# A change to a kernel

A Trainium2 kernel in raw Bass for eight cores. Each change is traced through the code before it is run; then its result is given, and at the end why.

## The inputs

From the reference program:

~~~python
kernel_name = 'mk_macaron_d1_jaxref_4096_70c49c'
~~~

The reference program's inputs, by name, type and shape, before any split over the cores:

~~~text
L0_attn_x: float32 [2, 4096, 4096]
L0_attn_Wq: float32 [4096, 4096]
L0_attn_Wk: float32 [128, 4096]
L0_attn_Wv: float32 [128, 4096]
L0_attn_Wo: float32 [4096, 4096]
L0_ffn_W_base: float32 [4096, 4096]
L0_ffn_b_base: float32 [4096]
L0_ffn_W_router: float32 [8, 4096]
L0_ffn_A: float32 [8, 16, 4096]
L0_ffn_B: float32 [8, 4096, 16]
~~~

## The kernel

This version passes the check below. Parts that the changes do not touch are left out, as marked.

~~~python
import numpy as np
import concourse.bass as bass
import concourse.mybir as mybir
from concourse.bass_utils import run_bass_kernel_spmd
from contextlib import ExitStack
F32 = mybir.dt.float32
BF16 = mybir.dt.bfloat16
AX = mybir.AxisListType
ALU = mybir.AluOpType
ACT = mybir.ActivationFunctionType
D = 4096
NC = 32
H = 32
DH = 128
OWN = 1024
EXT = 1536
NKC = EXT // 128
SCALE = 1.0 / float(np.sqrt(128.0))
EPS = 1e-5
AW = 56784
def resh(ap, shape):
    names = [chr(97 + i) for i in range(len(shape))]
    return ap.rearrange("p (" + " ".join(names) + ") -> p " + " ".join(names),
                        **{n: s for n, s in zip(names, shape)})
class Region:
    def __init__(self, t, off, words):
        self.t, self.off, self.end = t, off, off + words
    def f32(self, words, shape=None):
        o = self.off
        self.off += words
        assert self.off <= self.end, (self.off, self.end)
        ap = self.t[:, o:o + words]
        return resh(ap, shape) if shape else ap
    def bf16(self, n, shape=None):
        ap = self.f32((n + 1) // 2).bitcast(BF16)
        return resh(ap, shape) if shape else ap
    def sub(self, words):
        o = self.off
        self.off += words
        assert self.off <= self.end, (self.off, self.end)
        return Region(self.t, o, words)
    def again(self):
        return Region(self.t, self.off, self.end - self.off)
def program(T):
    nc = bass.Bass("TRN2", target_bir_lowering=False, dynamic_dma_scratch_size=2048)
    dt = lambda n, s, d=F32, k="ExternalInput": nc.dram_tensor(n, s, d, kind=k).ap()
# ... lines 47 to 56 left out
    bb_h = dt("bb", [128, NC])
    cos_h = dt("cosx", [3, 128, 512])
    sin_h = dt("sinx", [3, 128, 512])
    a01_h = dt("a01", [128, 16])
    vm_h = dt("vm", [128, NKC])
# ... lines 62 to 66 left out
    E = ctx.enter_context
    arena = E(nc.sbuf_tensor("arena", [128, AW], F32))
    PS = E(nc.psum_tensor("PS", [128, 4096], F32))
# ... lines 70 to 74 left out
    XCR = [root.sub(8192) for _ in range(3)]
    OR = root.sub(16384)
    WR = [root.sub(2048) for _ in range(3)]
    SGR = root.sub(4096)
    KVR = root.sub(4096)
    xc = [r.again().bf16(NC * 512, (NC, 512)) for r in XCR]
    wring = [r.bf16(NC * 128, (NC, 128)) for r in WR]
    stg_r = SGR.again()
    stg = [stg_r.f32(2048) for _ in range(2)]
    idb = cst.bf16(128)
    onesb = cst.bf16(128)
# ... lines 86 to 110 left out
    o1 = OR.again()
    ring_r = o1.sub(4736)
    ring4 = [ring_r.again().f32(4096)[:, k * 1024:(k + 1) * 1024] for k in range(4)]
    ring4 += [KVR.again().f32(4096)[:, k * 1024:(k + 1) * 1024] for k in range(4)]
    f_ar = ring_r.bf16(NC * 136, (NC, 136))
    xnt = [ring_r.bf16(D)]
    f1 = dict(ar=f_ar, acc1=o1.f32(1536), acc2=o1.f32(1536))
    bbr = o1.sub(2048)
    f1["bb"] = bbr.again().bf16(D)
    csr = [bbr.f32(512) for _ in range(4)]
    hwr = o1.sub(768)
    f1["hw"] = hwr.bf16(EXT)
    tpr = o1.sub(2048)
    xnt.append(tpr.again().bf16(D))
    tabh = [tpr.f32(512) for _ in range(2)]
    f1["tmp"] = [tpr.f32(512) for _ in range(2)]
    xsr = o1.sub(2048)
    f1["xs"] = [xsr.f32(512) for _ in range(4)]
    sqr = o1.sub(1024)
    f1["sqs"] = [sqr.again().f32(1024)[:, k * 512:(k + 1) * 512] for k in range(2)]
    vTb = [sqr.bf16(512) for _ in range(2)]
    OT = OR.again().bf16(2 * H * 512, (2, H, 512))
    x1r = XCR[1].again()
    f2 = dict(ar=x1r.bf16(NC * 136, (NC, 136)), bb=x1r.bf16(D),
              xs=[x1r.f32(512) for _ in range(4)], tmp=[x1r.f32(512) for _ in range(2)],
              hw=x1r.bf16(OWN))
    kv2 = KVR.again()
    f2.update(acc1=kv2.f32(1024), acc2=kv2.f32(1024), sqs=[kv2.f32(512) for _ in range(2)],
              rh=kv2.f32(1024))
    FF = {"f1": f1, "wo": f2, "f2": f2}
    kvr = KVR.again()
    krb = kvr.bf16(EXT)
    vext = kvr.bf16(NKC * 130, (NKC, 130))
    tab = [[kvr.f32(512) for _ in range(2)] for _ in range(2)]
    tab = {0: tab[0], 1: tab[1], 2: tabh}
    att = XCR[2].again()
    sgb = [att.bf16(3072) for _ in range(2)]
    rt1 = [att.f32(512) for _ in range(2)]
    rt2 = [att.f32(512) for _ in range(2)]
    qrb = [att.bf16(512) for _ in range(2)]
    utm = [att.f32(128) for _ in range(4)]
    obf = [att.bf16(128) for _ in range(8)]
    usm = [att.f32(16) for _ in range(2)]
    x2v = XCR[2].again().f32(8192)
    xbuf = [KVR.again().f32(4096), x2v[:, 0:4096], x2v[:, 4096:8192], SGR.again().f32(4096)]
    up0 = XCR[0].again().f32(8192)
    x2s = [up0[:, 4096 + k * 1024:4096 + (k + 1) * 1024] for k in range(4)]
    x2s += [x2v[:, k * 1024:(k + 1) * 1024] for k in range(8)]
    upo = OR.again().f32(8192)
    x2s += [upo[:, k * 1024:(k + 1) * 1024] for k in range(8)]
    xc3 = [xc[0], xc[2]]
    NAMES = ["cst", "setup", "cast", "rcopy", "pcopy", "hwcopy", "acczero",
             "moments", "sqrt", "normed", "turned", "mturn", "dmul", "hwt", "evac", "acc",
             "mlow", "mrcol", "mhwt", "mk", "mout", "mstat",
             "sq", "meanback", "varback", "ln", "rs1", "tables", "kvhalf", "krope", "vmul", "vdone",
             "mkv", "mvt", "c1v", "c1p", "mq", "rope", "qshift", "qmul", "qadd", "msc", "sig", "mav", "comb", "mtr", "ocopy",
             "c2v", "c2p"]
    NAMES += ["stg%d" % k for k in range(2)] + ["xa%d" % k for k in range(4)] + ["xb%d" % k for k in range(4)]
    NAMES += ["xs%d" % k for k in range(4)] + ["st%d" % k for k in range(4)]
    NAMES += ["rg%d" % k for k in range(8)] + ["ry%d" % k for k in range(20)] + ["cs%d" % k for k in range(2)]
    S = {n: E(nc.semaphore("s_" + n)) for n in NAMES}
    C = {n: 0 for n in NAMES}
    def up(name, key, by=1):
        C[name] += by
        T[name, key] = C[name]
        return S[name], by
    def at(name, key):
        return S[name], T.get((name, key), 1)
    TK, TV, TQ, TO, TF = 32, 33, 34, 66, 98
    halves = [(0, 0), (0, 1), (1, 0), (1, 1), ("wa", 0), ("wa", 1), (2, 0), (2, 1), ("bs", 0), ("bs", 1)]
    halves += [(k, hf) for k in range(3, TO + 7) for hf in range(2)] + [("wa2", 0), ("wa2", 1)]
    halves += [(TO + 7, 0), (TO + 7, 1), ("bs2", 0), ("bs2", 1)]
    halves += [(k, hf) for k in range(TO + 8, TF + 32) for hf in range(2)]
    HALF = {key: m for m, key in enumerate(halves)}
    def half_src(key):
        k, hf = key
        cols = slice(hf * 2048, (hf + 1) * 2048)
        if k in ("wa", "wa2"):
            return wa_h[:, cols]
        if k in ("bs", "bs2"):
            return bs_h[:, cols]
        if k < TK:
            return wb_h[k][:, cols]
        if k == TK:
            return wk_h[:, cols]
        if k == TV:
            return wv_h[:, cols]
        if k < TO:
            return wq_h[k - TQ][:, cols]
        if k < TF:
            return wo_h[k - TO][:, cols]
        return wb_h[k - TF][:, cols]
    def half_dst(key):
        k, hf = key
        ch = slice(hf * 16, (hf + 1) * 16)
        if k == "wa":
            return f1["ar"][:, ch, 0:128]
        if k == "wa2":
            return f2["ar"][:, ch, 0:128]
        if k == "bs":
            return resh(f1["bb"], (NC, 128))[:, ch, :]
        if k == "bs2":
            return resh(f2["bb"], (NC, 128))[:, ch, :]
        return wring[k % 3][:, ch, :]
# ... lines 215 to 222 left out
    EV = [("f1",) + p for p in order1] + [("wo",) + p for p in ordero] + [("f2",) + p for p in order2]
    EN = {key: n for n, key in enumerate(EV)}
    MM = [("f1",) + p for p in order1] + [("wo",) + p for p in ordero] + [("f2",) + p for p in prods2]
    MN = {key: n for n, key in enumerate(MM)}
    def bank_of(key):
        base = {"f1": 0, "wo": 96, "f2": 96}[key[0]]
        return (MN[key] - base) % 4
    def before_in_bank(key):
        n = MN[key] - 4
        return MM[n] if n >= 0 and (key[0] != "wo" or n >= 96) else None
    tile_last = {}
    for of in range(32):
        tile_last[of] = ("mk", ("f1", of, 2 if of < 29 else 1))
        tile_last[TO + of] = ("mout", ("wo", of, 1))
        tile_last[TF + of] = ("mk", ("f2", of, 1))
    tile_last[TK] = ("mkv", (1, 0))
    tile_last[TV] = ("mkv", (1, 1))
    for h in range(H):
        tile_last[TQ + h] = ("mq", 2 * h + 1)
    xslot = [0, 1, 2, 0, 1, 2, 0, 1, 2, 0, 3, 0]
    x1_seq = [(t, c) for t in (2, 0, 1) for c in range(0, NC, 2)]
    x1_slot = [n % 8 if n < 32 else n % 4 for n in range(48)]
    x1_after, nx = [], 8
    for n in range(48):
        x1_after.append([])
        while nx < 48 and nx - (8 if nx < 36 else 4) <= n:
            x1_after[n].append(nx)
            nx += 1
    x1_of = {}
    for n, (t, c) in enumerate(x1_seq):
        x1_of[(t, c)] = x1_of[(t, c + 1)] = n
    c1 = lambda n: "c1p" if n % 4 == 3 else "c1v"
    MB = {2: (6, 4), 0: (7, 5), 1: (6, 4)}
    x2_seq = [(t, c) for t in range(2) for c in range(0, NC, 2)]
    x2_slot = [n if n < 12 else 12 + (n - 12) % 8 for n in range(32)]
    x2_after, nx = [], 20
    for n in range(32):
# ... lines 260 to 264 left out
    for n, (t, c) in enumerate(x2_seq):
        x2_of[(t, c)] = x2_of[(t, c + 1)] = n
    c2 = lambda n: "c2p" if n % 4 == 3 else "c2v"
    MB2 = {0: (6, 4), 1: (7, 5)}
    NU = 2 * H
    SC_AT = [19, 21, 23, 25, 27, 29]
    SB = [(2,), (3,), (4,), (5,), (0, 1), (6, 7)]
    AV_AT = {14: 0, 16: 1}
    kv_bank = {2: (0, 1), 0: (2, 3), 1: (4, 5)}
    def ext_slot(e):
        return 8 + e if e < 2 else (e - 2 if e < 10 else e)
    def s_col(j, p):
        if 2 <= j <= 5:
            return (j - 2) * 512 + p * 128
        if j < 2:
            return 2048 + j * 256 + p * 128
        return 2560 + (j - 6) * 256 + (p - 2) * 128
    def sc_bank(u, k):
        return 2 + (6 * u + k) % 3
    def sync(sy):
        sy.dma_start(out=eyef, in_=eye_h).then_inc(*up("cst", 0, 16))
        sy.dma_start(out=bh, in_=bb_h).then_inc(*up("cst", 1, 16))
        sy.dma_start(out=vmf, in_=vm_h).then_inc(*up("cst", 2, 16))
        sy.dma_start(out=a01, in_=a01_h).then_inc(*up("cst", 3, 16))
        sy.dma_start(out=rst, in_=wr_h).then_inc(*up("cst", 4, 16))
        def half(*key):
            m = HALF[key]
            if m >= 2:
                sy.wait_ge(*at("cast", m - 2))
            if m in (10, 11):
                sy.wait_ge(*at("normed", 10))
            sy.dma_start(out=stg[m % 2], in_=half_src(key)).then_inc(*up("stg%d" % (m % 2), m, 16))
        def tile(k):
            half(k, 0)
            half(k, 1)
        def piece(i):
            k = xslot[i]
            if i == 10:
                sy.wait_ge(*at("cast", HALF[("bs", 1)]))
            earlier = [j for j in range(i) if xslot[j] == k]
            if earlier:
                sy.wait_ge(*at("normed", earlier[-1]))
            sy.dma_start(out=xbuf[k][:, 0:2048], in_=xp_h[i][:, 0:2048]).then_inc(*up("xa%d" % k, i, 16))
            sy.dma_start(out=xbuf[k][:, 2048:4096], in_=xp_h[i][:, 2048:4096]).then_inc(*up("xb%d" % k, i, 16))
        def residual(n):
            if n >= len(EV):
                return
            stage, of, t = EV[n]
            k = n % 4
            if stage == "wo" and n - 96 < 4:
                sy.wait_ge(*at("mq", NU - 1))
            elif n >= 4:
                sy.wait_ge(*at("st%d" % k, n - 4))
                before, before_of, _ = EV[n - 4]
                if before != "f2":
                    sy.wait_ge(*at("sq", n - 4))
                    if before_of < 29:
                        sy.wait_ge(*at("acc", ("a1", n - 4)))
            if stage == "f2":
                m = EN["wo", of, t]
                sy.wait_ge(*at("st%d" % (m % 4), m))
            src = {"f1": xr_h, "wo": x1h, "f2": x2h}[stage]
            sy.dma_start(out=FF[stage]["xs"][k], in_=src[t, of]).then_inc(*up("xs%d" % k, n, 16))
        def x1_load(n):
            t, c = x1_seq[n]
            k = x1_slot[n]
            earlier = [j for j in range(n) if x1_slot[j] == k]
            if earlier:
                sy.wait_ge(*at(c1(earlier[-1]), earlier[-1]))
            for of in (c, c + 1):
                m = EN["f1", of, t]
# ... lines 336 to 340 left out
            sy.dma_start(out=resh(ring4[k], (2, 512)), in_=x1h[t, c:c + 2].rearrange("c p n -> p c n")
                         ).then_inc(*up("rg%d" % k, n, 16))
        def x1_loads_behind(first, count):
            for n in range(first, first + count):
                for m in x1_after[n]:
                    x1_load(m)
# ... lines 347 to 362 left out
                residual(i - 5)
        for n in range(7, 10):
            residual(n)
        tile(3)
        for n in range(10, 13):
            residual(n)
        tile(4)
        tile(5)
        n = 13
        for of in range(3, 29):
            if of + 3 < 32:
                tile(of + 3)
            for t in range(3):
                residual(n)
                n += 1
                if of == 25:
                    for m in ((0, 1, 2, 3), (4, 5), (6, 7))[t]:
                        x1_load(m)
        def residual1(n):
            if n < 96:
                residual(n)
        tile(TK)
        residual1(91)
        residual1(92)
        residual1(93)
        x1_loads_behind(0, 2)
        residual1(94)
        x1_loads_behind(2, 5)
        residual1(95)
        x1_loads_behind(7, 5)
        x1_loads_behind(12, 4)
        tile(TV)
        x1_loads_behind(16, 5)
        tile(TQ)
        x1_loads_behind(21, 5)
        tile(TQ + 1)
        x1_loads_behind(26, 3)
        def table(t, j, earlier):
            sy.wait_ge(*at("mk", ("f1", 31, 1)))
            if earlier is not None:
                sy.wait_ge(*at("tables", (earlier, 1)))
            sy.dma_start(out=csr[2 * j], in_=cos_h[t]).then_inc(*up("cs%d" % j, (t, 0), 16))
            sy.dma_start(out=csr[2 * j + 1], in_=sin_h[t]).then_inc(*up("cs%d" % j, (t, 1), 16))
        table(2, 0, None)
        x1_loads_behind(29, 3)
        x1_loads_behind(32, 4)
        x1_loads_behind(36, 3)
        table(0, 1, None)
        x1_loads_behind(39, 4)
        x1_loads_behind(43, 5)
        table(1, 0, 2)
        for u in range(NU - 1):
            half(TQ + 2 + u // 2, u % 2)
        half(TO + 1, 1)
        tile(TO + 2)
        tile(TO + 3)
        for n in range(96, 101):
            residual(n)
        def x2_load(n):
            t, c = x2_seq[n]
            k = x2_slot[n]
            if n >= 20:
                sy.wait_ge(*at(c2(n - 8), n - 8))
            for of in (c, c + 1):
                m = EN["wo", of, t]
                sy.wait_ge(*at("st%d" % (m % 4), m))
            if n < 12:
                sy.wait_ge(*at("mtr", NU - 1))
                sy.wait_ge(*at("ocopy", NU - 1))
                sy.wait_ge(*at("comb", (NU - 1, 3)))
                sy.wait_ge(*at("qadd", NU - 1))
                sy.wait_ge(*at("mq", NU - 1))
            else:
                sy.wait_ge(*at("mout", ("wo", 31, 0)))
            sy.dma_start(out=resh(x2s[k], (2, 512)), in_=x2h[t, c:c + 2].rearrange("c p n -> p c n")
                         ).then_inc(*up("ry%d" % k, n, 16))
        def x2_loads_behind(first, count):
            for n in range(first, first + count):
                for m in x2_after[n]:
                    x2_load(m)
        def residualo(n):
            if n < 160:
                residual(n)
        n = 101
        for of in range(1, 29):
            if of > 1 and of not in (4, 5):
                tile(TO + of + 3)
            if of == 4:
# ... lines 451 to 504 left out
    def gpsimd(q):
# ... lines 506 to 508 left out
        def store(stage, of, t, sums=True):
            n = EN[stage, of, t]
            f = FF[stage]
            xs = f["xs"][n % 4]
            dst = {"f1": x1h, "wo": x2h, "f2": out_h}[stage]
            q.wait_ge(*at("evac", n))
            q.dma_start(out=dst[t, of], in_=xs).then_inc(*up("st%d" % (n % 4), n, 16))
            if sums:
                a1 = f["acc1"][:, tk(t)]
                a2 = f["acc2"][:, tk(t)]
                if (stage, t) in last_sum:
                    q.wait_ge(*at("acc", ("a2", last_sum[stage, t])))
                q.tensor_tensor(a1, a1, xs, ALU.add).then_inc(*up("acc", ("a1", n)))
                q.wait_ge(*at("sq", n))
                q.tensor_tensor(a2, a2, f["sqs"][n % 2], ALU.add).then_inc(*up("acc", ("a2", n)))
                last_sum[stage, t] = n
        for t in range(3):
            for of in range(3):
                store("f1", of, t)
        for of in range(3, 29):
            for t in range(3):
                store("f1", of, t)
        def center1(first, count):
            for n in range(first, first + count):
                if n % 4 == 3:
                    t, c = x1_seq[n]
                    q.wait_ge(*at("rg%d" % x1_slot[n], n))
                    q.wait_ge(*at("meanback", ("f1", t)))
                    q.wait_ge(*at("mk", ("f1", 31, t)))
                    q.tensor_tensor(xc[t][:, c:c + 2, :], resh(ring4[x1_slot[n]], (2, 512)),
                                    f1["acc1"][:, tk(t)].unsqueeze(1).broadcast_to([128, 2, 512]),
                                    ALU.subtract).then_inc(*up("c1p", n))
        store("f1", 29, 2, False)
        store("f1", 30, 2, False)
        store("f1", 31, 2, False)
        center1(0, 2)
        store("f1", 29, 0, False)
        center1(2, 5)
        store("f1", 30, 0, False)
        center1(7, 5)
        store("f1", 31, 0, False)
        center1(12, 4)
        store("f1", 29, 1, False)
        center1(16, 5)
        store("f1", 30, 1, False)
        center1(21, 5)
        store("f1", 31, 1, False)
        center1(26, 22)
        for u in range(NU):
            q.wait_ge(*at("qshift", u))
            if u == 0:
                q.wait_ge(*at("tables", (1, 1)))
            q.tensor_tensor(rt2[u % 2], rt2[u % 2], tab[u % 2][1], ALU.mult).then_inc(*up("qmul", u))
            q.wait_ge(*at("qmul", u))
            q.wait_ge(*at("rope", u))
            if u >= 2:
                q.wait_ge(*at("sig", (u - 2, 5)))
            q.tensor_tensor(qrb[u % 2], rt1[u % 2], rt2[u % 2], ALU.add).then_inc(*up("qadd", u))
        q.wait_ge(*at("acczero", "wo"))
        q.drain()
        store("wo", 0, 0)
        store("wo", 0, 1)
        for of in range(1, 29):
            for t in range(2):
                store("wo", of, t)
        def center2(first, count):
            for n in range(first, first + count):
                if n % 4 == 3:
                    t, c = x2_seq[n]
                    q.wait_ge(*at("ry%d" % x2_slot[n], n))
                    q.wait_ge(*at("meanback", ("wo", t)))
                    if n >= 8:
# ... lines 581 to 587 left out
                                    ALU.subtract).then_inc(*up("c2p", n))
        store("wo", 29, 0, False)
        store("wo", 30, 0, False)
        store("wo", 31, 0, False)
        center2(0, 3)
        store("wo", 29, 1, False)
        center2(3, 5)
        store("wo", 30, 1, False)
        center2(8, 5)
        store("wo", 31, 1, False)
        center2(13, 19)
        for of, t in order2:
            store("f2", of, t, False)
        for n in range(220, 224):
            q.wait_ge(*at("st%d" % (n % 4), n))
    def scalar(a):
        def cast(*key, parts=1, behind=None):
            m = HALF[key]
            k, hf = key
            if behind is not None:
                a.wait_ge(*behind)
            a.wait_ge(*at("stg%d" % (m % 2), m))
            if not isinstance(k, str) and k >= 3 and hf == 0:
                a.wait_ge(*at(*tile_last[k - 3]))
            src, dst = resh(stg[m % 2], (16, 128)), half_dst(key)
            n = 16 // parts
            for j in range(parts - 1):
                a.activation(dst[:, j * n:(j + 1) * n, :], src[:, j * n:(j + 1) * n, :], ACT.Copy)
            a.activation(dst[:, 16 - n:16, :], src[:, 16 - n:16, :], ACT.Copy).then_inc(*up("cast", m))
        def tile(k, parts=1):
            cast(k, 0, parts=parts)
            cast(k, 1, parts=parts)
        def deviation(i):
            a.wait_ge(*at("moments", i))
            a.activation(std[i % 2], meanvar[i % 2][:, 1:2], ACT.Sqrt, bias=eps4, scale=4.0).then_inc(*up("sqrt", i))
        def turned(i):
            t, p = i // 4, i % 4
            for g in range(4):
                a.wait_ge(*at("mturn", (i, g)))
                a.activation(xc[t][:, 8 * g:8 * g + 8, p * 128:(p + 1) * 128],
                             resh(bankh(6 + g % 2)[:, 0:1024], (8, 128)), ACT.Copy).then_inc(*up("turned", (i, g)))
        def gate(stage, t):
            if stage == "f2":
                a.wait_ge(*at("mrcol", t))
                if t > 0:
                    a.wait_ge(*at("hwt", (stage, t - 1)))
                a.activation(rcol, bank(6)[:, 0:4], ACT.Copy).then_inc(*up("rcopy", t))
            a.wait_ge(*at("dmul", (stage, t)))
            a.activation(p1, dm, ACT.Sigmoid, scale=2.0)
            a.activation(p2, dm, ACT.Sigmoid, scale=-2.0).then_inc(*up("pcopy", (stage, t)))
        def hwcopy(stage, t):
            a.wait_ge(*at("mhwt", (stage, t)))
            a.activation(FF[stage]["hw"][:, tk(t)], bankh(4)[:, 0:512], ACT.Copy).then_inc(*up("hwcopy", (stage, t)))
        def sq(stage, of, t):
            n = EN[stage, of, t]
            f = FF[stage]
            a.wait_ge(*at("evac", n))
            if stage == "wo" and n - 96 < 2:
                a.wait_ge(*at("acczero", "wo"))
            elif n >= 2:
                a.wait_ge(*at("acc", ("a2", n - 2)))
            a.activation(f["sqs"][n % 2], f["xs"][n % 4], ACT.Square).then_inc(*up("sq", n))
        def late(stage, of, t):
            n = EN[stage, of, t]
            f = FF[stage]
            s = f["sqs"][n % 2].bitcast(BF16)
            a.wait_ge(*at("evac", n))
            ps, po, pt = EV[n - 2]
            if po < 29:
                a.wait_ge(*at("acc", ("a2", n - 2)))
            else:
                a.wait_ge(*at("mstat", (ps, pt, po - 29)))
            a.activation(s[:, 0:512], f["xs"][n % 4], ACT.Copy)
            a.activation(s[:, 512:1024], f["xs"][n % 4], ACT.Square).then_inc(*up("sq", n))
        def stat(stage, t, mb):
            f = FF[stage]
            a.wait_ge(*at("mstat", (stage, t, 2)))
            a.activation(f["acc1"][:, tk(t)], bank(mb), ACT.Copy)
            a.activation(f["acc2"][:, tk(t)], bank(mb), ACT.Square).then_inc(*up("meanback", (stage, t)))
        for i in range(3):
            deviation(i)
            turned(i)
        cast(0, 0)
        deviation(3)
        turned(3)
        cast(0, 1)
        tile(1)
        a.wait_ge(*at("cst", 4))
        a.activation(f1["ar"][:, :, 128:136], resh(rst, (NC, 8)), ACT.Copy)
        cast("wa", 0)
        cast("wa", 1)
        tile(2)
        gate("f1", 0)
        hwcopy("f1", 0)
        for i in range(4, 8):
            deviation(i)
            turned(i)
        cast("bs", 0)
        cast("bs", 1)
        for of in range(3):
            sq("f1", of, 0)
        deviation(8)
        gate("f1", 1)
        hwcopy("f1", 1)
        for of in range(3):
            deviation(9 + of)
            turned(8 + of)
            sq("f1", of, 1)
        turned(11)
        tile(3)
        gate("f1", 2)
        hwcopy("f1", 2)
        for of in range(3):
            sq("f1", of, 2)
        tile(4)
        for of in range(3, 29):
            tile(of + 2)
            for t in range(3):
                sq("f1", of, t)
        tile(31)
        late("f1", 29, 2)
        late("f1", 30, 2)
        late("f1", 31, 2)
        stat("f1", 2, 6)
        late("f1", 29, 0)
        late("f1", 30, 0)
        late("f1", 31, 0)
        stat("f1", 0, 7)
        late("f1", 29, 1)
        tile(TK)
        late("f1", 30, 1)
        tile(TV)
        late("f1", 31, 1)
        tile(TQ)
        def rs1(t):
            a2 = f1["acc2"][:, tk(t)]
            a.wait_ge(*at("varback", ("f1", t)))
            a.activation(a2, a2, ACT.Ln, bias=eps1, scale=1.0).then_inc(*up("ln", ("f1", t)))
            a.wait_ge(*at("ln", ("f1", t)))
            a.activation(a2, a2, ACT.Exp, scale=-0.5).then_inc(*up("rs1", t))
        stat("f1", 1, 6)
        rs1(2)
        rs1(0)
        tile(TQ + 1)
        rs1(1)
        def ocopy(u):
            a.wait_ge(*at("mtr", u))
            if u == 0:
                a.wait_ge(*at("vdone", 1))
                for of, t in ((31, 0), (31, 2), (31, 1), (30, 1), (29, 1)):
                    n = EN["f1", of, t]
                    a.wait_ge(*at("st%d" % (n % 4), n))
                a.wait_ge(*at("c1p", 47))
            a.activation(OT[:, u % 2, u // 2, :], bankh(7)[:, 0:512], ACT.Copy).then_inc(*up("ocopy", u))
        def sigmoid(u, k):
            a.wait_ge(*at("msc", (u, k)))
            if u >= 2:
                a.wait_ge(*at("mav", (u - 2, 3)))
            a.activation(sgb[u % 2][:, k * 512:(k + 1) * 512], bank(sc_bank(u, k)), ACT.Sigmoid,
                         scale=SCALE).then_inc(*up("sig", (u, k)))
        def qshift(u):
            a.wait_ge(*at("rope", u))
            if u >= 2:
                a.wait_ge(*at("qadd", u - 2))
            a.activation(rt2[u % 2][0:64], bank(u % 2)[64:128], ACT.Copy)
            a.activation(rt2[u % 2][64:128], bank(u % 2)[0:64], ACT.Copy).then_inc(*up("qshift", u))
        for u in range(NU):
            qshift(u)
            if u < NU - 1:
                cast(TQ + 2 + u // 2, u % 2, parts=2)
            else:
                cast(TO + 1, 1, parts=2)
            if u >= 2:
                ocopy(u - 2)
# ... lines 762 to 767 left out
        for of in range(1, 29):
# ... lines 769 to 773 left out
            for t in range(2):
# ... lines 775 to 778 left out
                if of in (4, 5) and t == 0:
                    name = "wa2" if of == 4 else "bs2"
                    cast(name, 0)
                    cast(name, 1)
        tile(TO + 31)
        late("wo", 29, 0)
# ... lines 785 to 793 left out
        def rs2(t):
            rh = f2["rh"][:, tk(t)]
            a.wait_ge(*at("varback", ("wo", t)))
            a.activation(rh, f2["acc2"][:, tk(t)], ACT.Ln, bias=eps4, scale=4.0).then_inc(*up("ln", ("wo", t)))
            a.wait_ge(*at("ln", ("wo", t)))
            a.activation(rh, rh, ACT.Exp, scale=-0.5).then_inc(*up("rs1", ("wo", t)))
        stat("wo", 1, 7)
        rs2(0)
# ... lines 802 to 813 left out
    def vector(v):
# ... lines 815 to 822 left out
        v.drain()
        v.tensor_scalar(bh, bh, 0.5, None, ALU.mult)
        v.memset(f1["acc1"], 0.0)
        v.memset(f1["acc2"], 0.0).then_inc(*up("acczero", "f1"))
        def normalise(i):
            j, k = i % 2, xslot[i]
            x = xbuf[k]
            for g in range(8):
                if g == 0:
                    v.wait_ge(*at("xa%d" % k, i))
                if g == 4:
                    v.wait_ge(*at("xb%d" % k, i))
                v.bn_stats(stats[j][:, g, :], x[:, g * 512:(g + 1) * 512])
            v.drain()
# ... lines 837 to 842 left out
            v.tensor_scalar(xnt[j], x, meanvar[j][:, 0:1], rstd[j], ALU.subtract,
                            ALU.mult).then_inc(*up("normed", i))
        arv = resh(PS[:, 4 * 512:6 * 512], (4, 256))
        b8 = lambda x: x.unsqueeze(2).broadcast_to([128, 4, 8])
        def gating(stage, t):
# ... lines 848 to 853 left out
            v.drain()
            v.scalar_tensor_tensor(msk, eq1, -1e30, ltm, ALU.mult, ALU.add)
            v.drain()
            v.reduce_max(m2, msk, axis=AX.X)
            v.drain()
            v.tensor_tensor(eq2, msk, b8(m2), ALU.is_equal)
            if stage == "f1":
                v.tensor_tensor(dm, m1, m2, ALU.subtract).then_inc(*up("dmul", (stage, t)))
            else:
                v.tensor_tensor(dm, m1, m2, ALU.subtract)
                v.drain()
                v.wait_ge(*at("rcopy", t))
                v.tensor_tensor(dm, dm, rcol, ALU.mult).then_inc(*up("dmul", (stage, t)))
            v.wait_ge(*at("pcopy", (stage, t)))
            v.scalar_tensor_tensor(eq1, eq1, 2.0, b8(p1), ALU.mult, ALU.mult)
            v.scalar_tensor_tensor(eq2, eq2, 2.0, b8(p2), ALU.mult, ALU.mult)
            v.drain()
            v.tensor_tensor(eq1, eq1, eq2, ALU.add)
            v.drain()
            h4 = resh(hwt, (4, 8, 16))
            if (stage, t) != ("f1", 0):
                v.wait_ge(*at("mhwt", (stage, t - 1) if t > 0 else ("f1", 2)))
            for p in range(3):
                v.tensor_tensor(h4[:, p], resh(arv[:, p, 0:128], (8, 16)),
                                eq1[:, p, :].unsqueeze(2).broadcast_to([128, 8, 16]), ALU.mult)
            v.tensor_tensor(h4[:, 3], resh(arv[:, 3, 0:128], (8, 16)),
                            eq1[:, 3, :].unsqueeze(2).broadcast_to([128, 8, 16]),
                            ALU.mult).then_inc(*up("hwt", (stage, t)))
        def evac(stage, of, t):
            key = (stage, of, t)
            n = EN[key]
            f = FF[stage]
            xs = f["xs"][n % 4]
            b = bank(bank_of(key))
            v.wait_ge(*at("mout", key))
            v.wait_ge(*at("xs%d" % (n % 4), n))
            if stage == "wo":
                v.tensor_tensor(xs, b, xs, ALU.add).then_inc(*up("evac", n))
            elif stage == "f1":
                v.scalar_tensor_tensor(xs, b, bh[:, of:of + 1], xs, ALU.add, ALU.add).then_inc(*up("evac", n))
            else:
                if of == 0:
                    v.wait_ge(*at("rs1", ("wo", t)))
                v.tensor_tensor(b, b, f["rh"][:, tk(t)], ALU.mult)
                v.drain()
                v.scalar_tensor_tensor(xs, b, bh[:, of:of + 1], xs, ALU.add, ALU.add).then_inc(*up("evac", n))
        def varback(stage, t, sb):
            a2 = FF[stage]["acc2"][:, tk(t)]
            v.wait_ge(*at("meanback", (stage, t)))
            v.tensor_tensor(a2, bank(sb), a2, ALU.subtract).then_inc(*up("varback", (stage, t)))
        for i in range(4):
            normalise(i)
# ... lines 906 to 918 left out
        for of in range(3, 29):
            for t in range(3):
                evac("f1", of, t)
        def center1(first, count):
            for n in range(first, first + count):
                if n % 4 != 3:
                    t, c = x1_seq[n]
                    v.wait_ge(*at("rg%d" % x1_slot[n], n))
                    if n % 16 == 0:
                        v.wait_ge(*at("meanback", ("f1", t)))
                        v.wait_ge(*at("mk", ("f1", 31, t)))
                    v.tensor_tensor(xc[t][:, c:c + 2, :], resh(ring4[x1_slot[n]], (2, 512)),
                                    bank(MB[t][0]).unsqueeze(1).broadcast_to([128, 2, 512]),
                                    ALU.subtract).then_inc(*up("c1v", n))
        evac("f1", 29, 2)
        evac("f1", 30, 2)
        evac("f1", 31, 2)
        varback("f1", 2, 4)
        center1(0, 2)
        evac("f1", 29, 0)
        center1(2, 5)
        evac("f1", 30, 0)
        center1(7, 5)
        evac("f1", 31, 0)
        center1(12, 4)
        varback("f1", 0, 5)
        evac("f1", 29, 1)
        center1(16, 5)
        evac("f1", 30, 1)
        center1(21, 5)
        evac("f1", 31, 1)
        def tables(t, j):
            a2 = f1["acc2"][:, tk(t)]
            v.wait_ge(*at("cs%d" % j, (t, 1)))
            v.wait_ge(*at("rs1", t))
            v.tensor_tensor(tab[t][0], csr[2 * j], a2, ALU.mult)
            v.tensor_tensor(tab[t][1], csr[2 * j + 1], a2, ALU.mult).then_inc(*up("tables", (t, 1)))
            v.drain()
        def rotate(src, tb, r1, r2):
            v.tensor_tensor(r1, src, tb[0], ALU.mult)
            v.tensor_tensor(r2[0:64], src[64:128], tb[1][0:64], ALU.mult)
            return v.tensor_tensor(r2[64:128], src[0:64], tb[1][64:128], ALU.mult)
        def keys(t):
            v.wait_ge(*at("mkv", (t, 0)))
            if t == 2:
                v.wait_ge(*at("c1v", 30))
                v.wait_ge(*at("c1p", 31))
            rotate(bank(kv_bank[t][0]), tab[t], f1["tmp"][0], f1["tmp"][1]).then_inc(*up("kvhalf", (t, 0)))
            v.drain()
            v.tensor_tensor(krb[:, tk(t)], f1["tmp"][0], f1["tmp"][1], ALU.add).then_inc(*up("krope", t))
        def values(t):
            j = t % 2
            v.wait_ge(*at("mkv", (t, 1)))
            if t == 2:
                v.wait_ge(*at("mstat", ("f1", 1, 2)))
            if t == 0:
                v.wait_ge(*at("mvt", 2))
            v.tensor_tensor(vTb[j], bank(kv_bank[t][1]), f1["acc2"][:, tk(t)],
                            ALU.mult).then_inc(*up("vmul", t))
        def values_back(t):
            sl = slice(t * 4, t * 4 + 4)
            v.wait_ge(*at("mvt", t))
            v.tensor_tensor(vext[:, sl, 0:128], resh(bankh(7)[:, 0:512], (4, 128)),
                            vmb[:, sl].unsqueeze(2).broadcast_to([128, 4, 128]), ALU.mult)
            v.tensor_copy(vext[:, sl, 128:129], vmb[:, sl].unsqueeze(2)).then_inc(*up("vdone", t))
        center1(26, 3)
        varback("f1", 1, 4)
        tables(2, 0)
        center1(29, 3)
        keys(2)
        center1(32, 4)
        values(2)
        center1(36, 3)
        tables(0, 1)
        values_back(2)
        keys(0)
        center1(39, 4)
        values(0)
        center1(43, 5)
        v.memset(vext[:, :, 129:130], 0.0)
        values_back(0)
        tables(1, 0)
        keys(1)
        values(1)
        values_back(1)
        def rope(u):
            j = u % 2
            v.wait_ge(*at("mq", u))
            if u >= 2:
                v.wait_ge(*at("qadd", u - 2))
            v.tensor_tensor(rt1[j], bank(j), tab[j][0], ALU.mult).then_inc(*up("rope", u))
        def combine(u, p):
            sm = usm[p // 2]
            s0 = bank(5)[:, 128:129]
            win = bass.AP(s0.tensor, s0.offset, [s0.ap[0], (512, 2), (130, 2), (130, 2)])
            Q = (u % 2) * 4 + p
            v.wait_ge(*at("mav", (u, p + 1)))
            v.reduce_sum(resh(sm[:, 0:4], (2, 2)), win, axis=AX.X)
            v.drain()
            v.reciprocal(sm[:, 4:8], sm[:, 0:4])
            v.drain()
            v.tensor_tensor(sm[:, 8:12], sm[:, 4:8], a01[:, 2 * Q:2 * Q + 4], ALU.mult)
            v.drain()
            v.tensor_tensor(sm[:, 12:14], resh(sm[:, 8:12], (2, 2))[:, :, 0], resh(sm[:, 8:12], (2, 2))[:, :, 1],
                            ALU.add)
            for i in range(2):
                v.tensor_scalar(utm[2 * i], bank(5 + i)[:, 0:128], sm[:, 8 + 2 * i:9 + 2 * i], None, ALU.mult)
            v.drain()
            for i in range(2):
                v.scalar_tensor_tensor(utm[2 * i + 1], bank(5 + i)[:, 130:258], sm[:, 12 + i:13 + i], utm[2 * i],
                                       ALU.mult, ALU.add)
            v.drain()
            if u >= 2 and p == 0:
                v.wait_ge(*at("mtr", u - 2))
            for i in range(2):
                v.scalar_tensor_tensor(obf[(u % 2) * 4 + p + i], bank(5 + i)[:, 260:388],
                                       sm[:, 9 + 2 * i:10 + 2 * i], utm[2 * i + 1],
                                       ALU.mult, ALU.add).then_inc(*up("comb", (u, p + i)))
        for u in range(NU + 2):
            if u < NU:
# ... lines 1039 to 1048 left out
        def center2(first, count):
            for n in range(first, first + count):
                if n % 4 != 3:
                    t, c = x2_seq[n]
                    v.wait_ge(*at("ry%d" % x2_slot[n], n))
                    if n % 16 == 0:
                        v.wait_ge(*at("meanback", ("wo", t)))
# ... lines 1056 to 1083 left out
    def tensor(t_):
        pe = t_
        def weights(k, c):
            if c == 0:
                pe.wait_ge(*at("cast", HALF[(k, 0)]))
            if c == 16:
                pe.wait_ge(*at("cast", HALF[(k, 1)]))
        def turn(i):
            x = xnt[i % 2]
# ... lines 1093 to 1105 left out
        def lowrank(stage, xct, t, p):
# ... lines 1107 to 1110 left out
            if stage == "f1":
                pe.wait_ge(*at("turned", (4 * t + p, 3)))
                if t == 0 and p == 0:
                    pe.wait_ge(*at("cast", HALF[("wa", 1)]))
                if t > 0 and p == 0:
                    pe.wait_ge(*at("hwcopy", ("f1", t - 1)))
                if t > 0 and p == 2:
                    pe.wait_ge(*at("hwt", ("f1", t - 1)))
            else:
                if t == 0 and p == 0:
                    pe.wait_ge(*at("cast", HALF[("bs2", 1)]))
                    pe.wait_ge(*at("varback", ("wo", 0)))
                if t == 0 and p == 2:
# ... lines 1124 to 1129 left out
        def rcolumn(t):
            rh = f2["rh"][:, tk(t)]
            pe.wait_ge(*at("rs1", ("wo", t)))
            if t == 1:
                pe.wait_ge(*at("rcopy", 0))
            for p in range(3):
                pe.matmul(bank(6)[:, p:p + 1], rh[0:1, p * 128:(p + 1) * 128], one1[0:1, 0:1], start=True, stop=True)
            pe.matmul(bank(6)[:, 3:4], rh[0:1, 384:512], one1[0:1, 0:1], start=True,
                      stop=True).then_inc(*up("mrcol", t))
        def gtrans(stage, t):
            pe.wait_ge(*at("hwt", (stage, t)))
            for p in range(3):
                pe.transpose(bankh(4)[:, p * 128:(p + 1) * 128], hwt[:, p * 128:(p + 1) * 128], idb)
            pe.transpose(bankh(4)[:, 384:512], hwt[:, 384:512], idb).then_inc(*up("mhwt", (stage, t)))
        def products(key, xct, k, between=None, stop=False, last=True):
            w = wring[k % 3]
            b = bank(bank_of(key))
# ... lines 1147 to 1149 left out
            for c in range(NC):
                weights(k, c)
                mm = pe.matmul(b, w[:, c, :], xct[:, c, :], start=(c == 0), stop=(stop and c == NC - 1))
                if c == NC - 1:
                    mm.then_inc(*up("mout" if stop else "mk", key))
                if between is not None:
                    between(c)
        def bias(key):
            stage, of, t = key
            f = FF[stage]
            if of < 3:
                pe.wait_ge(*at("hwcopy", (stage, t)))
            pe.matmul(bank(bank_of(key)), f["bb"][:, of * 128:(of + 1) * 128], f["hw"][:, tk(t)], start=False,
                      stop=True).then_inc(*up("mout", key))
        def stat(stage, t, n, mb, sb):
            f = FF[stage]
            if n == 0:
                last = EN[stage, 28, t]
                pe.wait_ge(*at("acc", ("a2", last)))
                pe.matmul(bank(mb), onesf, f["acc1"][:, tk(t)], start=True, stop=False)
                pe.matmul(bank(sb), onesf, f["acc2"][:, tk(t)], start=True, stop=False)
            m = EN[stage, 29 + n, t]
            s = f["sqs"][m % 2].bitcast(BF16)
            pe.wait_ge(*at("sq", m))
            pe.matmul(bank(mb), onesb, s[:, 0:512], start=False, stop=(n == 2))
            pe.matmul(bank(sb), onesb, s[:, 512:1024], start=False,
                      stop=(n == 2)).then_inc(*up("mstat", (stage, t, n)))
        def lowranks(t):
            for p in range(4):
                lowrank("f1", xc[t], t, p)
# ... lines 1180 to 1189 left out
        lowranks(1)
        pe.wait_ge(*at("cast", HALF[("bs", 1)]))
        for of in range(3):
            bias(("f1", of, 0))
# ... lines 1194 to 1213 left out
        def stat1(t, n):
            def between(c):
                if c == 18:
                    if n == 0 and t == 2:
                        pe.wait_ge(*at("turned", (11, 3)))
                        pe.wait_ge(*at("hwcopy", ("f1", 2)))
                        pe.wait_ge(*at("hwt", ("f1", 2)))
                    stat("f1", t, n, *MB[t])
            return between
        def stat11(c):
            if c == 18:
                pe.wait_ge(*at("c1v", 14))
                pe.wait_ge(*at("varback", ("f1", 2)))
                stat("f1", 1, 0, *MB[1])
        def group1(of, t, between=None):
            products(("f1", of, t), xc[t], of, between)
            bias(("f1", of, t))
# ... lines 1231 to 1238 left out
        group1(31, 1, stat11)
        def keyval(t, which, between=None):
            k = (TK, TV)[which]
            w = wring[k % 3]
# ... lines 1243 to 1263 left out
        def vtrans(t):
            pe.wait_ge(*at("vmul", t))
            if t == 2:
                pe.wait_ge(*at("c1v", 30))
                pe.wait_ge(*at("c1p", 31))
            if t == 0:
                pe.wait_ge(*at("vdone", 2))
            if t == 1:
                pe.wait_ge(*at("vdone", 0))
            for p in range(3):
                pe.transpose(bankh(7)[:, p * 128:(p + 1) * 128], vTb[t % 2][:, p * 128:(p + 1) * 128], idb)
            pe.transpose(bankh(7)[:, 384:512], vTb[t % 2][:, 384:512], idb).then_inc(*up("mvt", t))
        def stat12(c):
            if c == 10:
                stat("f1", 1, 1, *MB[1])
            if c == 18:
                stat("f1", 1, 2, *MB[1])
# ... lines 1281 to 1284 left out
        vtrans(2)
        def queries(u, between=None):
            h, hf = u // 2, u % 2
            w = wring[(TQ + h) % 3]
# ... lines 1289 to 1291 left out
            else:
                pe.wait_ge(*at(*(("kvhalf", (2, 0)) if u == 0 else ("vmul", 2))))
            for c in range(NC):
                if h == 0 and c % 2 == 0:
# ... lines 1296 to 1303 left out
        def score(u, k):
# ... lines 1305 to 1311 left out
            else:
                pe.wait_ge(*at("sig", (u, k - 3) if k >= 3 else (u - 1, k + 3)))
            for i, j in enumerate(js):
                s = ext_slot(4 * (u % 2) + j)
# ... lines 1316 to 1334 left out
        def otrans(u):
            pe.wait_ge(*at("comb", (u, 3)))
            if u > 0:
                pe.wait_ge(*at("ocopy", u - 1))
            for p in range(3):
                pe.transpose(bankh(7)[:, p * 128:(p + 1) * 128], obf[(u % 2) * 4 + p], idb)
            pe.transpose(bankh(7)[:, 384:512], obf[(u % 2) * 4 + 3], idb).then_inc(*up("mtr", u))
        def attend(u):
            def between(c):
                if u >= 1 and c in AV_AT:
                    weigh(u - 1, AV_AT[c])
                if u >= 2 and c == 17:
                    otrans(u - 2)
                if u < NU and c in SC_AT:
                    score(u, SC_AT.index(c))
                if u >= 1 and c == 31:
                    weigh(u - 1, 2)
                    weigh(u - 1, 3)
            return between
# ... lines 1354 to 1360 left out
        def first(t, u, between):
            pe.wait_ge(*at("ocopy", u - 3))
            pe.wait_ge(*at("rope", u - 2 if t == 1 else u - 1))
            pe.wait_ge(*at("qshift", u - 2 if t == 1 else u - 1))
            w = wring[TO % 3]
            for c in range(NC):
                if c < 31:
                    weights(TO, c)
                    pe.matmul(bank(t), w[:, c, :], OT[:, t, c, :], start=(c == 0), stop=False)
                between(c)
        def last_head(t):
            pe.wait_ge(*at("ocopy", NU - 2 + t))
            pe.matmul(bank(t), wring[TO % 3][:, 31, :], OT[:, t, 31, :], start=False,
                      stop=True).then_inc(*up("mout", ("wo", 0, t)))
# ... lines 1375 to 1378 left out
        def stat2(t, n):
            def between(c):
                if c == 18:
                    if n == 0 and t == 0:
                        pe.wait_ge(*at("sig", (NU - 1, 5)))
                        pe.wait_ge(*at("comb", (NU - 1, 3)))
                    stat("wo", t, n, *MB2[t])
            return between
# ... lines 1387 to 1398 left out
        products(("wo", 31, 1), OT[:, 1], TO + 31, stat2(1, 1), stop=True)
        def centred(t, between=None):
            def run(c):
                if between is not None:
                    between(c)
                if c % 2 == 1 and c < 31:
                    n = x2_of[(t, c + 1)]
                    pe.wait_ge(*at(c2(n), n))
            pe.wait_ge(*at(c2(16 * t), 16 * t))
            return run
        def group2(of, t, between=None):
            products(("f2", of, t), xc3[t], TF + of, between)
        group2(0, 0, centred(0, stat2(1, 2)))
# ... lines 1412 to 1442 left out
def build():
    T = {}
    program(T)[1].close()
    known = dict(T)
    made = program(T)
    assert known == T
    return made
def _rope_tables(pos):
    inv = 1.0 / (10000.0 ** (np.arange(0, DH, 2, dtype=np.float32) / np.float32(DH)))
    f = np.outer(pos.astype(np.float32), inv)
    cos = np.zeros((len(pos), DH), dtype=np.float32)
    sin = np.zeros((len(pos), DH), dtype=np.float32)
    cos[:, 0::2] = np.cos(f); cos[:, 1::2] = np.cos(f)
    sin[:, 0::2] = np.sin(f); sin[:, 1::2] = np.sin(f)
    return cos, sin
def _tiles(w):
    o, i = w.shape
    return np.ascontiguousarray(
        w.reshape(o // 128, 128, i // 128, 128).transpose(0, 3, 2, 1)).reshape(o // 128, 128, i)
def kernel(L0_attn_x, L0_attn_Wq, L0_attn_Wk, L0_attn_Wv, L0_attn_Wo,
           L0_ffn_W_base, L0_ffn_b_base, L0_ffn_W_router, L0_ffn_A, L0_ffn_B):
    x = np.asarray(L0_attn_x, np.float32)
    B, S, _ = x.shape
# ... lines 1466 to 1525 left out
~~~

## The check

Each version is built for the chip and then run in the instruction-level simulator with its race detector on. The run must end, and the outputs must be finite and agree with the reference within bounds. A version can fail by a data race, a semaphore race, a deadlock, NaN or inf, wrong values, a read of memory that it has not written, or a refusal by the build. The simulator fills memory that was never written with NaN and refuses most reads of bytes that still belong to an earlier tile.

## Change 1, to the kernel above

~~~diff
--- before.py
+++ after.py
@@ -129,6 +129,7 @@
     sqr = o1.sub(1024)
     f1["sqs"] = [sqr.again().f32(1024)[:, k * 512:(k + 1) * 512] for k in range(2)]
     vTb = [sqr.bf16(512) for _ in range(2)]
+    cs_of = {2: tabh, 0: (csr[0], csr[1]), 1: (csr[2], csr[3])}
     OT = OR.again().bf16(2 * H * 512, (2, H, 512))
     x1r = XCR[1].again()
     f2 = dict(ar=x1r.bf16(NC * 136, (NC, 136)), bb=x1r.bf16(D),
@@ -165,9 +166,9 @@
              "sq", "meanback", "varback", "ln", "rs1", "tables", "kvhalf", "krope", "vmul", "vdone",
              "mkv", "mvt", "c1v", "c1p", "mq", "rope", "qshift", "qmul", "qadd", "msc", "sig", "mav", "comb", "mtr", "ocopy",
              "c2v", "c2p"]
-    NAMES += ["stg%d" % k for k in range(2)] + ["xa%d" % k for k in range(4)] + ["xb%d" % k for k in range(4)]
+    NAMES += ["stg%d" % k for k in range(2)] + ["kv%d" % k for k in range(2)] + ["xa%d" % k for k in range(4)] + ["xb%d" % k for k in range(4)]
     NAMES += ["xs%d" % k for k in range(4)] + ["st%d" % k for k in range(4)]
-    NAMES += ["rg%d" % k for k in range(8)] + ["ry%d" % k for k in range(20)] + ["cs%d" % k for k in range(2)]
+    NAMES += ["rg%d" % k for k in range(8)] + ["ry%d" % k for k in range(20)] + ["cs%d" % k for k in range(3)]
     S = {n: E(nc.semaphore("s_" + n)) for n in NAMES}
     C = {n: 0 for n in NAMES}
     def up(name, key, by=1):
@@ -381,7 +382,9 @@
         def residual1(n):
             if n < 96:
                 residual(n)
-        tile(TK)
+        def table(t):
+            sy.dma_start(out=cs_of[t][0], in_=cos_h[t]).then_inc(*up("cs%d" % t, 0, 16))
+            sy.dma_start(out=cs_of[t][1], in_=sin_h[t]).then_inc(*up("cs%d" % t, 1, 16))
         residual1(91)
         residual1(92)
         residual1(93)
@@ -389,28 +392,14 @@
         residual1(94)
         x1_loads_behind(2, 5)
         residual1(95)
-        x1_loads_behind(7, 5)
-        x1_loads_behind(12, 4)
-        tile(TV)
-        x1_loads_behind(16, 5)
-        tile(TQ)
-        x1_loads_behind(21, 5)
-        tile(TQ + 1)
-        x1_loads_behind(26, 3)
-        def table(t, j, earlier):
-            sy.wait_ge(*at("mk", ("f1", 31, 1)))
-            if earlier is not None:
-                sy.wait_ge(*at("tables", (earlier, 1)))
-            sy.dma_start(out=csr[2 * j], in_=cos_h[t]).then_inc(*up("cs%d" % j, (t, 0), 16))
-            sy.dma_start(out=csr[2 * j + 1], in_=sin_h[t]).then_inc(*up("cs%d" % j, (t, 1), 16))
-        table(2, 0, None)
-        x1_loads_behind(29, 3)
-        x1_loads_behind(32, 4)
-        x1_loads_behind(36, 3)
-        table(0, 1, None)
-        x1_loads_behind(39, 4)
-        x1_loads_behind(43, 5)
-        table(1, 0, 2)
+        x1_loads_behind(7, 13)
+        table(2)
+        x1_loads_behind(20, 3)
+        sy.wait_ge(*at("mk", ("f1", 31, 1)))
+        table(0)
+        x1_loads_behind(23, 6)
+        table(1)
+        x1_loads_behind(29, 19)
         for u in range(NU - 1):
             half(TQ + 2 + u // 2, u % 2)
         half(TO + 1, 1)
@@ -549,11 +538,11 @@
         store("f1", 31, 0, False)
         center1(12, 4)
         store("f1", 29, 1, False)
-        center1(16, 5)
+        center1(16, 4)
         store("f1", 30, 1, False)
-        center1(21, 5)
+        center1(20, 3)
         store("f1", 31, 1, False)
-        center1(26, 22)
+        center1(23, 25)
         for u in range(NU):
             q.wait_ge(*at("qshift", u))
             if u == 0:
@@ -606,7 +595,7 @@
             k, hf = key
             if behind is not None:
                 a.wait_ge(*behind)
-            a.wait_ge(*at("stg%d" % (m % 2), m))
+            a.wait_ge(*at(("kv%d" if k in (TK, TV, TQ, TQ + 1) else "stg%d") % (m % 2), m))
             if not isinstance(k, str) and k >= 3 and hf == 0:
                 a.wait_ge(*at(*tile_last[k - 3]))
             src, dst = resh(stg[m % 2], (16, 128)), half_dst(key)
@@ -704,8 +693,14 @@
             tile(of + 2)
             for t in range(3):
                 sq("f1", of, t)
+        def fetch(*key):
+            m = HALF[key]
+            a.wait_ge(*at("cast", m - 2))
+            a.dma_start(out=stg[m % 2], in_=half_src(key)).then_inc(*up("kv%d" % (m % 2), m, 16))
         tile(31)
+        fetch(TK, 0)
         late("f1", 29, 2)
+        fetch(TK, 1)
         late("f1", 30, 2)
         late("f1", 31, 2)
         stat("f1", 2, 6)
@@ -714,11 +709,16 @@
         late("f1", 31, 0)
         stat("f1", 0, 7)
         late("f1", 29, 1)
-        tile(TK)
+        cast(TK, 0)
+        cast(TK, 1)
+        fetch(TV, 0)
+        fetch(TV, 1)
         late("f1", 30, 1)
-        tile(TV)
+        cast(TV, 0)
         late("f1", 31, 1)
-        tile(TQ)
+        fetch(TQ, 0)
+        cast(TV, 1)
+        fetch(TQ, 1)
         def rs1(t):
             a2 = f1["acc2"][:, tk(t)]
             a.wait_ge(*at("varback", ("f1", t)))
@@ -728,8 +728,12 @@
         stat("f1", 1, 6)
         rs1(2)
         rs1(0)
+        rs1(1)
+        cast(TQ, 0)
+        cast(TQ, 1)
+        fetch(TQ + 1, 0)
+        fetch(TQ + 1, 1)
         tile(TQ + 1)
-        rs1(1)
         def ocopy(u):
             a.wait_ge(*at("mtr", u))
             if u == 0:
@@ -943,16 +947,16 @@
         center1(12, 4)
         varback("f1", 0, 5)
         evac("f1", 29, 1)
-        center1(16, 5)
+        center1(16, 4)
         evac("f1", 30, 1)
-        center1(21, 5)
+        center1(20, 3)
         evac("f1", 31, 1)
-        def tables(t, j):
+        def tables(t):
             a2 = f1["acc2"][:, tk(t)]
-            v.wait_ge(*at("cs%d" % j, (t, 1)))
+            v.wait_ge(*at("cs%d" % t, 1))
             v.wait_ge(*at("rs1", t))
-            v.tensor_tensor(tab[t][0], csr[2 * j], a2, ALU.mult)
-            v.tensor_tensor(tab[t][1], csr[2 * j + 1], a2, ALU.mult).then_inc(*up("tables", (t, 1)))
+            v.tensor_tensor(tab[t][0], cs_of[t][0], a2, ALU.mult)
+            v.tensor_tensor(tab[t][1], cs_of[t][1], a2, ALU.mult).then_inc(*up("tables", (t, 1)))
             v.drain()
         def rotate(src, tb, r1, r2):
             v.tensor_tensor(r1, src, tb[0], ALU.mult)
@@ -981,23 +985,21 @@
             v.tensor_tensor(vext[:, sl, 0:128], resh(bankh(7)[:, 0:512], (4, 128)),
                             vmb[:, sl].unsqueeze(2).broadcast_to([128, 4, 128]), ALU.mult)
             v.tensor_copy(vext[:, sl, 128:129], vmb[:, sl].unsqueeze(2)).then_inc(*up("vdone", t))
-        center1(26, 3)
+        center1(23, 6)
         varback("f1", 1, 4)
-        tables(2, 0)
         center1(29, 3)
+        tables(2)
         keys(2)
+        values(2)
         center1(32, 4)
-        values(2)
-        center1(36, 3)
-        tables(0, 1)
+        tables(0)
+        keys(0)
+        center1(36, 12)
+        v.memset(vext[:, :, 129:130], 0.0)
         values_back(2)
-        keys(0)
-        center1(39, 4)
         values(0)
-        center1(43, 5)
-        v.memset(vext[:, :, 129:130], 0.0)
         values_back(0)
-        tables(1, 0)
+        tables(1)
         keys(1)
         values(1)
         values_back(1)
~~~

### Trace

1. The hunks in order.
- `cs_of` names the landing buffers of the tables: `tabh` for 2, `csr[0..1]` for 0, `csr[2..3]` for 1.
- `NAMES` gains `kv0`, `kv1` and `cs2`.
- Sync loses `tile(TK)`, `tile(TV)`, `tile(TQ)`, `tile(TQ + 1)`; `table(t)` loses its inner waits; the x1 loads are regrouped.
- GpSimd regroups `center1` as 16+4, 20+3, 23+25.
- `cast` waits on `kv` for the four moved tiles.
- Scalar gains `fetch`, which loads `stg[m % 2]` from its own queue; the casts and `rs1(1)` move.
- Vector regroups `center1`; `tables`, `keys`, `values`, `values_back` and the `vext` memset are reordered.

2. Build matters. Three semaphores are added and no SBUF. `a.dma_start` is a plain load without cast, which the Trainium skill's DMA page allows from ACT. `k in (TK, TV, TQ, TQ + 1)` with a string key is simply false. Each half comes in a pair, so m has the parity of hf: (TK,0) is 10 + 29*2 = 68, and (TQ+1,1) is 75.

3. Can `stg` be overwritten too early? `fetch` runs `a.wait_ge(*at("cast", m - 2))`: 68 waits for cast 66, which is (31,0), and 69 for cast 67. The earlier sync DMA into that buffer was itself awaited by cast 66 through `stg0`. After the moved block, sync issues (TQ+2,0), m=76, behind cast 74. The buffer changes hands in order both ways.

4. Counts of `kv0`: TK gives 16, TV 32, TQ 48, TQ+1 64. The second DMA is issued only after cast 68, which waited for 16, so two DMAs never share the count in flight. `cs%d` has two DMAs, and `tables` waits for key 1, the value 32, which needs both in full. The order of `cast` increments stays 68 to 75.

5. Does the DMA into `tabh` collide with `xnt[1]`, which shares `tpr` words 0 to 1023? `table(2)` follows loads up to 27. These wait for stores of f1 outputs, whose products come long after the turns that read `xnt`. The chain of `mturn`, `turned`, `mout`, `evac`, `st` closes that. `tmp` begins at word 1024. `tables(2)` multiplies in place, after `cs2` reaches 32.

6. Does table 0 hit the bias rows? `csr` lies on `f1["bb"]`. `wait_ge(*at("mk", ("f1", 31, 1)))` comes before the last bias, since `bias` follows `products`. That bias reads bf16 columns 3968 to 4095, words 1984 to 2047, inside `csr[3]`. Table 0 writes words 0 to 1023. Matmuls complete in program order by the Trainium skill's TensorE page, so every earlier bias is done.

7. Table 1 does write `csr[3]`, and its own wait is gone. What orders it after the last bias? It follows `x1_loads_behind(23, 6)`. At n=24 `x1_after` holds load 32 (32 - 8 = 24), slot 0, whose previous user is 24, so sync waits for `c1v` 24. Vector issues `center1(23, 6)` after `evac("f1", 31, 1)`, which waits for `mout` (31,1), raised by that bias. The order exists.

8. Sync and the loads. `x1_loads_behind(7, 13)` issues loads 15 to 27. Load 27 needs `c1p` 19: GpSimd does it in `center1(16, 4)` after the store of (29,1), whose residual 93 is already issued. `x1_loads_behind(20, 3)` issues 28 to 30, needing `c1v` 20 to 22, now ahead of `evac` (31,1). Residual 95 is issued before all of this, so that evac can run. Load 31 needs `c1p` 23, behind store (31,1) only. Vector needs only loads to 28 before `varback("f1", 1, 4)`. Then 32 to 35 arrive by `x1_loads_behind(23, 6)`, and 36 to 47 follow on slots 0 to 3. No circle appears.

9. Scalar's order. `cast(TK,0)` needs `mk` (29,1), `cast(TV,0)` needs `mk` (30,1), and `late("f1", 31, 1)` needs evac (31,1); none needs a later cast. `stat("f1", 1, 6)` needs `mstat` (1,2) from `stat12`. If that rides on a key or value product, TK and TV are both cast before it. `rs1(1)` now precedes the casts of TQ and TQ+1, and needs `varback` 1, which Vector reaches after center 28 and `meanback` 1. It no longer sits behind `mkv` (1,0), so the dependency loosens.

10. Vector's order: center to 31, tables 2, keys 2, values 2, center 32 to 35, tables 0, keys 0, center 36 to 47, then `values_back(2)`. `keys(0)` before `values_back(2)` needs `mkv` (0,0) without `vdone` 2; printed waits for `vdone` 2 stand only in `vtrans(0)`. `keyval` is partly left out, as are the calls around it. Could TensorE reach `mkv` (0,0) only behind t=1 centres? Formerly `keys(0)` ran after centre 38, so an order requiring all 48 would already have stuck; a token t=0 product needs only `c1` up to 31. `vtrans(2)` needs `vmul` 2, `c1v` 30 and `c1p` 31, all ahead. The increments of `kvhalf`, `vmul`, `vdone` and `tables` keep the order 2, 0, 1.

11. KVR reuse. `krb` takes words 0 to 767, `vext` 768 to 1547, `tab[0]` 1548 to 2571, `tab[1]` to 3595; ring slots 4 to 7 hold the same 4096 words, last used by n=28 to 31. `keys(2)` waits for `c1v` 30 and `c1p` 31 before `krb`; `tables(0)` and the memset come later on the same queue. Loads 32 and up use `n % 4`. Safe.

12. Reads after writes on Vector: `tables` ends in `v.drain()` before `keys`, and `keys` drains before the add. `vTb[0]` is rewritten by `values(0)` only after `mvt` 2; `values(2)` keeps its wait for `mstat` (1,2), since `vTb` shares `sqs`. The memset covers column 129 only, now before every `vdone`.

13. PSUM. Centres of t=1 read bank 6, keys and values banks 0 to 5, `vtrans` bank 7 after `c1v` 30. Query 0 writes bank 0 after `kvhalf` 2, query 1 bank 1 after `vmul` 2. `ocopy(0)` overwrites OR after `vdone` 1, behind `tables(1)`, so the table buffers are free.

14. No fault follows from the printed lines. The riskiest new access is the DMA of table 1 over the last bias rows, closed by load 32's wait for `c1v` 24 behind `evac` (31,1). The remaining doubt is a hang through the unprinted `keyval` order. The forecast is a pass.

Verdict before the run: it passes the check (chance of passing: 84 in 100).

### Result

The version passed the check. It also gave the right result on a Trainium2 chip.

## Why change 1 passed

A near version deadlocked:

~~~text
DeadlockException: Deadlock detected!
simulate(): machine quiescent with 5 timeline(s) still parked — deadlock:
  Core 0: DVE waits for ACT, ACT waits for SP, SP waits for DVE.
  Core 0: DVE is stuck at I-6907 (EventSemaphore, just before kernel.py:907): s_meanback (Sem123) is 2 and must be >= 3. ACT I-3953 (Activation, kernel.py:655) would add 1, but comes 28 instructions after I-3925, where ACT is stuck; 2 more instructions would add to it.
[cut]
~~~

From that version to this one:

~~~diff
--- before.py
+++ after.py
@@ -167,5 +167,5 @@
              "mkv", "mvt", "c1v", "c1p", "mq", "rope", "qshift", "qmul", "qadd", "msc", "sig", "mav", "comb", "mtr", "ocopy",
              "c2v", "c2p"]
-    NAMES += ["stg%d" % k for k in range(2)] + ["xa%d" % k for k in range(4)] + ["xb%d" % k for k in range(4)]
+    NAMES += ["stg%d" % k for k in range(2)] + ["kv%d" % k for k in range(2)] + ["xa%d" % k for k in range(4)] + ["xb%d" % k for k in range(4)]
     NAMES += ["xs%d" % k for k in range(4)] + ["st%d" % k for k in range(4)]
     NAMES += ["rg%d" % k for k in range(8)] + ["ry%d" % k for k in range(20)] + ["cs%d" % k for k in range(3)]
@@ -596,5 +596,5 @@
             if behind is not None:
                 a.wait_ge(*behind)
-            a.wait_ge(*at("stg%d" % (m % 2), m))
+            a.wait_ge(*at(("kv%d" if k in (TK, TV, TQ, TQ + 1) else "stg%d") % (m % 2), m))
             if not isinstance(k, str) and k >= 3 and hf == 0:
                 a.wait_ge(*at(*tile_last[k - 3]))
@@ -697,5 +697,5 @@
             m = HALF[key]
             a.wait_ge(*at("cast", m - 2))
-            a.dma_start(out=stg[m % 2], in_=half_src(key)).then_inc(*up("stg%d" % (m % 2), m, 16))
+            a.dma_start(out=stg[m % 2], in_=half_src(key)).then_inc(*up("kv%d" % (m % 2), m, 16))
         tile(31)
         fetch(TK, 0)
~~~

Change 1 moves eight loads from SP to ACT, and their semaphore is where it could most easily have broken. `up` fixes a wait value when its line is traced: `C[name] += by`, then `T[name, key] = C[name]`. `sync` stands before `scalar` in the code; the lines that call them are left out, and the stall below fits tracing in that order.

In the near version `fetch` counts on `stg%d`, so key 68 gets a value above every even half counted in `sync`, including m=76 and later. The even halves 0 to 66 (34 of them) plus the fetch itself can supply only 35 × 16 = 560 by then. SP issues m=76 only behind `cast` 74, which ACT reaches after cast 68.

The message fits. Counting one instruction per wait, DMA and activation from the first wait of `cast(TK, 0)` at I-3925, the second activation of `stat("f1", 1, 6)` is I-3953: 28 later, as printed. That activation would bring `s_meanback` to 3, which `varback("f1", 1, 4)` awaits. SP is likely at load 36, waiting for `c1v` 32 behind that varback.

In the passing version ACT alone increments `kv0` and `kv1`, so the values 16, 32, 48, 64 follow issue order, and `a.wait_ge(*at("cast", m - 2))` keeps one load in flight on each. The rule comes from the code; the message agrees with it.

The trace in hindsight. The forecast was right. Step 4 decided the semaphore question: it counts `kv0` as 16, 32, 48, 64 with no two DMAs sharing the count in flight, and that recount holds. It does not say why `stg` could not have carried the same loads, and step 14 names table 1 over the bias rows as the riskiest access instead. That access is also properly closed, by load 32's wait for `c1v` 24.

Step 9 ("If that rides on a key or value product") and step 10 (the `keyval` order) rested on left-out lines; the pass settles the hang doubt for this version.

To carry over. When loads move to another engine's queue in a kernel whose wait values are counted in tracing order, check that each semaphore's increments are traced in the order in which they can run; a semaphore shared by two queues can demand counts that come only later.
